# A change to a kernel

A Trainium2 kernel in raw Bass for eight cores. Each change is traced through the code before it is run; then its result is given, and at the end why.

## The inputs

From the reference program:

~~~python
kernel_name = 'mk_seq_postln_d1_jaxref_1024_e19dae'
def setup_inputs(seed: int = 0):
    np.random.seed(seed)
    _w = jnp.asarray
    def _L0_attn_setup():
        import jax, jax.numpy as jnp
        import numpy as np
        B, T, D, H = (4, 8192, 1024, 16)
        EPS = 1e-05
        key = jax.random.key(seed)
        ks = jax.random.split(key, 10)
        s = 1.0 / np.sqrt(D)
        return {'x': jax.random.normal(ks[0], (B, T, D), jnp.float32), 'Wq': jax.random.normal(ks[1], (D, D), jnp.float32) * s, 'bq': jax.random.normal(ks[2], (D,), jnp.float32) * 0.01, 'Wk': jax.random.normal(ks[3], (D, D), jnp.float32) * s, 'bk': jax.random.normal(ks[4], (D,), jnp.float32) * 0.01, 'Wv': jax.random.normal(ks[5], (D, D), jnp.float32) * s, 'bv': jax.random.normal(ks[6], (D,), jnp.float32) * 0.01, 'Wh': jax.random.normal(ks[7], (D, D), jnp.float32) * s, 'bh': jax.random.normal(ks[8], (D,), jnp.float32) * 0.01, 'gamma': jnp.ones((D,), jnp.float32), 'beta': jnp.zeros((D,), jnp.float32)}
    _L0_attn_in = _L0_attn_setup()
    def _L0_ffn_setup():
        import jax, jax.numpy as jnp
        import numpy as np
        EPS = 1e-05
        def _quantize(W):
            gamma = jnp.mean(jnp.abs(W))
            return jnp.clip(jnp.round(W / (gamma + EPS)), -1.0, 1.0)
        key = jax.random.key(seed)
        k_x, k_w1, k_b1, k_w2, k_b2 = jax.random.split(key, 5)
        n_embd = 1024
        d_ff = 4 * n_embd
        B, S = (4, 4096)
        bound1 = 1.0 / np.sqrt(n_embd)
        bound2 = 1.0 / np.sqrt(d_ff)
        x = jax.random.normal(k_x, (B, S, n_embd), dtype=jnp.float32)
        W1 = jax.random.uniform(k_w1, (d_ff, n_embd), jnp.float32, -bound1, bound1)
        b1 = jax.random.uniform(k_b1, (d_ff,), jnp.float32, -bound1, bound1)
        W2 = jax.random.uniform(k_w2, (n_embd, d_ff), jnp.float32, -bound2, bound2)
        b2 = jax.random.uniform(k_b2, (n_embd,), jnp.float32, -bound2, bound2)
        return {'x': x, 'W1': W1, 'b1': b1, 'W2': W2, 'b2': b2}
    _L0_ffn_in = _L0_ffn_setup()
    _d = {
        "L0_attn_x": _L0_attn_in["x"],
        "L0_attn_Wq": _L0_attn_in["Wq"],
        "L0_attn_bq": _L0_attn_in["bq"],
        "L0_attn_Wk": _L0_attn_in["Wk"],
        "L0_attn_bk": _L0_attn_in["bk"],
        "L0_attn_Wv": _L0_attn_in["Wv"],
        "L0_attn_bv": _L0_attn_in["bv"],
        "L0_attn_Wh": _L0_attn_in["Wh"],
        "L0_attn_bh": _L0_attn_in["bh"],
        "L0_attn_gamma": _L0_attn_in["gamma"],
        "L0_attn_beta": _L0_attn_in["beta"],
        "L0_ffn_W1": _L0_ffn_in["W1"],
        "L0_ffn_b1": _L0_ffn_in["b1"],
        "L0_ffn_W2": _L0_ffn_in["W2"],
        "L0_ffn_b2": _L0_ffn_in["b2"],
    }
    _x0 = _d["L0_attn_x"]
    _d["L0_attn_x"] = jax.random.normal(jax.random.fold_in(jax.random.key(seed), 1), (32, 2048, 1024), dtype=_x0.dtype)
    del _x0
    return _d
~~~

## The kernel

This version passes the check below. Parts that the changes do not touch are left out, as marked.

~~~python
import contextlib
import numpy as np
import concourse.bass as bass
import concourse.mybir as mybir
from concourse.bass_utils import run_bass_kernel_spmd
F32 = mybir.dt.float32
BF16 = mybir.dt.bfloat16
F16 = mybir.dt.float16
F8 = mybir.dt.float8e4
AF = mybir.ActivationFunctionType
ALU = mybir.AluOpType
AX = mybir.AxisListType
P = 128
D = 1024
# ... lines 15 to 17 left out
FF = 4096
FCN = FF // P
EPS = 1e-5
NG = 16
XS = 256.0
XFW = 14 * 512
NR = 2
QW = 17 * P
WNAMES = ("WkT", "WvT", "WqT", "WhT")
BIAS = ("bk", "bv", "bq", "bh")
def build_nc(B, T):
    TPB = T // P
    NT = B * TPB
    NP = NT // 2
# ... lines 32 to 37 stand in the diff
    ident_d = nc.dram_tensor("ident", [P, P], F32, kind="ExternalInput").ap()
    w_d = {}
    for nm, shp in [("WqT", [D, D]), ("bq", [D]), ("WkT", [D, D]), ("bk", [D]),
                    ("WvT", [D, D]), ("bv", [D]), ("WhT", [D, D]), ("bh", [D]),
                    ("gamma", [D]), ("beta", [D]),
                    ("W1T", [D, FF]), ("b1", [FF]), ("W2T", [FF, D]), ("b2", [D])]:
        w_d[nm] = nc.dram_tensor(nm, shp, F32, kind="ExternalInput").ap()
    out_d = nc.dram_tensor("out", [B, T, D], F32, kind="ExternalOutput").ap()
    x2_d = nc.dram_tensor("x2scr", [B, T, D], F32, kind="Internal").ap()
# ... lines 47 to 52 stand in the diff
        return dram[b, r:r + P, :]
    def w1_tile(t):
        return w_d["W1T"][(t // 4) * P:(t // 4 + 1) * P, (t % 4) * 1024:(t % 4 + 1) * 1024]
    def w2_tile(t):
        return w_d["W2T"][t * P:(t + 1) * P, :]
    with contextlib.ExitStack() as es:
        def place(at, tensors):
            made = []
            for name, shape, dt, size in tensors:
                made.append(nc.alloc_sbuf_tensor_at(name, [P] + shape, dt, offset=at))
                at += (size + 63) // 64 * 64
            assert at <= nc.sbuf_usable_end, at - nc.sbuf_usable_end
            return made, at
        base = (nc.sbuf_base + 63) // 64 * 64
        (id32, ones32, ones16, b1c, sm, st_r, st_b, st_e, bnst, mv, gcol, bt, gc, m6, m6r, sel), base = place(
            base, [
                ("id32", [P], F32, 512), ("ones32", [P], F32, 512), ("ones16", [P], BF16, 256),
                ("b1c", [FCN], F32, 128), ("sm", [152], F32, 608), ("st_r", [NT], F32, 4 * NT),
                ("st_b", [NT], F32, 4 * NT), ("st_e", [NT], F32, 4 * NT), ("bnst", [2, 12], F32, 96),
                ("mv", [2, 8], F32, 64), ("gcol", [2 * FCN], F32, 256),
                ("bt", [DC, 2], F32, 64), ("gc", [DC], F32, 32), ("m6", [6], F32, 24), ("m6r", [6], F32, 24),
                ("sel", [8], F32, 32)])
        (WF, aXT, BROW, HR, KB0, KB1, KB2, VB0, VB1, VB2, aT), abase = place(base, [
            ("WF", [2, 7, 2, 4, 512], BF16, 114688), ("aXT", [56, P], F16, 14336), ("BROW", [2, 1024], BF16, 4096),
            ("HR", [1024], BF16, 2048)] + [(f"KB{i}", [1024], F32, 4096) for i in range(3)]
            + [(f"VB{i}", [1024], F32, 4096) for i in range(3)] + [("aT", [512], F32, 2048)])
        KB, VB = (KB0, KB1, KB2), (VB0, VB1, VB2)
        (aSTG, XA, XB, EK0, EK1, V160, V161, AST, GW), _ = place(abase, [
            ("aSTG", [14, 512], F16, 14336), ("XA", [1024], F32, 4096), ("XB", [1024], F32, 4096),
            ("EK0", [2048], BF16, 4096), ("EK1", [2048], BF16, 4096), ("V160", [2048], BF16, 4096),
            ("V161", [2048], BF16, 4096), ("AST", [2, 1024], BF16, 4096), ("GW", [1024], F32, 4096)])
        EK, V16 = (EK0, EK1), (V160, V161)
        (WL0, WL1), _ = place(abase + 14336 + 8192, [("WL0", [2, 1024], F32, 8192), ("WL1", [2, 1024], F32, 8192)])
# ... lines 86 to 112 stand in the diff
        P_V = es.enter_context(nc.psum_tensor("P_V", [P, 1024], F32))
        P_A = es.enter_context(nc.psum_tensor("P_A", [P, 512], F32))
        P_SP = es.enter_context(nc.psum_tensor("P_SP", [P, 512], F32))
        P_T = es.enter_context(nc.psum_tensor("P_T", [P, 1024], F32))
        BX = (P_K[:, 0:512], P_V[:, 512:1024])
        BY = (P_K[:, 512:1024], P_A[:, :])
        BZ = (P_V[:, 0:512], P_SP[:, :])
        P_O = (P_K, P_V)
        X_P, Y_P, Z_P = (P_A, P_SP), P_T[:, 0:512], P_T[:, 512:1024]
        d_c0, d_c1, d_c2, d_b1 = sem("d_c0"), sem("d_c1"), sem("d_c2"), sem("d_b1")
# ... lines 123 to 129 stand in the diff
        d_out = (sem("d_out0"), sem("d_out1"))
        v_const, pe_br, v_brow = sem("v_const"), sem("pe_br"), sem("v_brow")
        s_ws, v_wcomb, s_whi, v_wf = sem("s_ws"), sem("v_wcomb"), sem("s_whi"), sem("v_wf")
        v_var, s_std, v_stat, s_xh = sem("v_var"), sem("s_std"), sem("v_stat"), sem("s_xh")
        v_acomb, s_ahi, v_alo = sem("v_acomb"), sem("s_ahi"), sem("v_alo")
        pe_2, pe_5, pe_7 = ((sem("pe_2a"), sem("pe_2b")), (sem("pe_5a"), sem("pe_5b")), (sem("pe_7a"), sem("pe_7b")))
        pe_3, pe_4 = (sem("pe_3a"), sem("pe_3b")), (sem("pe_4a"), sem("pe_4b"))
        pe_1, pe_6 = (sem("pe_1a"), sem("pe_1b")), (sem("pe_6a"), sem("pe_6b"))
        s_n1, s_n2, s_n3 = ((sem("s_n1a"), sem("s_n1b")), (sem("s_n2a"), sem("s_n2b")), (sem("s_n3a"), sem("s_n3b")))
        v_q11, v_q22 = (sem("v_q11a"), sem("v_q11b")), (sem("v_q22a"), sem("v_q22b"))
        v_q12, s_c21 = (sem("v_q12a"), sem("v_q12b")), (sem("s_c21a"), sem("s_c21b"))
        v_sub, s_exp, s_ehi, v_elo = sem("v_sub"), sem("s_exp"), sem("s_ehi"), sem("v_elo")
        v_vp, s_vhi, v_vlo, pe_a, v_asb = sem("v_vp"), sem("s_vhi"), sem("v_vlo"), sem("pe_a"), sem("v_asb")
# ... lines 143 to 150 stand in the diff
                                                           sem("pe_p7"), sem("pe_p3"), sem("pe_p4"))
        s_1, s_2, s_3, s_h1, s_h21, s_h22 = (sem("s_1"), sem("s_2"), sem("s_3"), sem("s_h1"), sem("s_h21"),
                                             sem("s_h22"))
        v_c11, v_c22, v_c12, v_ring, v_store = sem("v_c11"), sem("v_c22"), sem("v_c12"), sem("v_ring"), sem("v_store")
        pe_ring, pe_end, pe_most = sem("pe_ring"), sem("pe_end"), sem("pe_most")
        d_res, g_b2 = (sem("d_res0"), sem("d_res1")), sem("g_b2")
        v_r2, v_var3, s_std3, v_o = sem("v_r2"), sem("v_var3"), sem("s_std3"), sem("v_o")
# ... lines 158 to 160 left out
        GT0 = 112
        c128 = sm[:, 144:146]
        negc = sm[:, 146:148]
# ... lines 164 to 173 left out
        F_P1, F_P2, F_P3, F_P4, F_P5, F_P6, F_P7 = range(7)
        FORMS = (F_P5, F_P1, F_P6, F_P7, F_P3, F_P2, F_P4)
        FPOS = {F_P1: 0, F_P2: 1, F_P6: 2, F_P5: 3, F_P7: 4, F_P3: 5, F_P4: 6}
# ... lines 177 to 189 stand in the diff
                         allow_slow_non_contiguous=True).then_inc(d_c1, 16)
            sp.dma_start(out=bt[:, :, 0:1], in_=w_d["beta"].rearrange("(c p one) -> p c one", p=P, one=1),
                         allow_slow_non_contiguous=True).then_inc(d_c2, 16)
            sp.dma_start(out=b1c[:, :], in_=w_d["b1"].rearrange("(c p) -> p c", p=P),
# ... lines 194 to 205 left out
            def q_in(p, u):
                m = 2 * p + 1 - (1 - u)
                sp.wait_ge(d_qst[u], 16 * (p + 1))
                if m >= 2:
                    sp.wait_ge(pe_y, m - 1)
                sp.dma_start_transpose(out=QT[u][:, :, :], in_=q_d[m]).then_inc(d_qt[u], 16)
# ... lines 212 to 214 left out
            for n in range(2 * NP):
# ... lines 216 to 220 left out
                if ps == 1 and p >= 1:
                    q_in(p - 1, 0)
                if n + 1 < 2 * NP:
                    aforms_in(n + 1, 1)
# ... lines 225 to 263 stand in the diff
                    forms_out(2 * s + 3)
        def gpsimd_program(g):
            def x_in(q):
                if q >= 1:
                    g.wait_ge(v_alo, 7 * q)
                g.dma_start(out=XA[:, :], in_=rows(x_d, 2 * q)).then_inc(d_xa, 16)
# ... lines 270 to 290 left out
            for p in range(NP):
                for t in range(GPP * p, GPP * (p + 1)):
# ... lines 293 to 298 left out
                    if t == GPP * p and p >= 2 and (p - 1) % PPB == 0:
                        b = (p - 1) // PPB - 1
                        g.wait_ge(v_asb, b + 1)
                        g.dma_start(out=a_d[b], in_=AST[:, :, :].rearrange("p a b -> p (a b)")).then_inc(d_ast, 16)
            g.wait_ge(v_asb, B)
            g.dma_start(out=a_d[B - 1], in_=AST[:, :, :].rearrange("p a b -> p (a b)")).then_inc(d_ast, 16)
            bias_in(2)
            for i in range(8, 16):
                w_in(i)
# ... lines 308 to 327 stand in the diff
                        if m == 0:
                            g.wait_ge(v_wf, 7 * 16)
                            g.wait_ge(pe_br, 16)
                        if m >= 4:
                            g.wait_ge(d_x2st[m % 4], 16 * (m // 4))
# ... lines 333 to 345 stand in the diff
                if e >= 2:
                    g.wait_ge(d_out[e % 2], 16 * (e // 2))
                g.dma_start(out=RES[e % 2][:, :], in_=rows(x2_d, tile_of(s, hi, sub))).then_inc(d_res[e % 2], 16)
                g.wait_ge(d_res[e % 2], 16 * (e // 2 + 1))
                g.tensor_tensor(out=RES[e % 2][:, :], in0=RES[e % 2][:, :], in1=b2b[:, :],
                                op=ALU.add).then_inc(g_b2, 1)
                if e >= 1:
                    s1, hi1, sub1 = (e - 1) // 4, ((e - 1) // 2) % 2, (e - 1) % 2
# ... lines 354 to 360 left out
        def vector_program(v):
# ... lines 362 to 402 left out
            def aforms(q):
                xal, xah, xbl, xbh = XA[:, 0:512], XA[:, 512:1024], XB[:, 0:512], XB[:, 512:1024]
# ... lines 405 to 506 left out
            def copy_A(b):
# ... lines 508 to 510 left out
                for lo in range(2):
                    for e in range(2):
# ... lines 513 to 518 left out
                        else:
                            ins = v.scalar_tensor_tensor(out=dst[1], in0=src, scalar=1.0 / XS, in1=dst[0],
# ... lines 521 to 536 left out
            for p in range(NP + 1):
                live, prev, ahead = p < NP, p >= 1, p + 2 < NP
# ... lines 539 to 586 left out
            v.tensor_scalar(out=st_e[:, :], in0=st_e[:, :], scalar1=EPS, scalar2=None, op0=ALU.mult)
            v.tensor_tensor(out=hc16[:, 4, :], in0=st_r[:, :], in1=hc16[:, 3, :], op=ALU.subtract)
            v.scalar_tensor_tensor(out=hc16[:, 1, :], in0=st_b[:, :], scalar=-1.0, in1=hc16[:, 0, :],
                                   op0=ALU.mult, op1=ALU.subtract)
# ... lines 591 to 596 stand in the diff
                v.tensor_scalar(out=c_rcp(u), in0=c_rcp(u), scalar1=st_r[:, t:t + 1], scalar2=None, op0=ALU.mult)
                v.drain()
                v.tensor_tensor(out=heads(qb[:, :]), in0=heads(qb[:, :]), in1=per_head(c_rcp(u)),
                                op=ALU.mult).then_inc(v_qn, 1)
# ... lines 601 to 626 left out
            def z_end(p, u):
                v.wait_ge(s_std2, 2 * p + u + 1)
                v.reciprocal(out=mv[:, u, 3:4], in_=mv[:, u, 2:3])
# ... lines 630 to 635 stand in the diff
                if live:
                    c11(0, n)
                if prev:
# ... lines 639 to 647 left out
                if last:
                    z_end(p - 2, 0)
# ... lines 650 to 655 stand in the diff
                    c22(0, n)
                    c22(1, n)
# ... lines 658 to 664 left out
                if prev:
                    sm_qlo(p - 1, 1)
                    z_res(p - 1, 1)
# ... lines 668 to 710 stand in the diff
                        F_P3: xb[:, 512:1024], F_P2: xa[:, 512:1024], F_P4: xa[:, 512:1024]}[f]
# ... lines 712 to 719 stand in the diff
                    v.tensor_tensor(out=xa[:, 0:512], in0=xb[:, 512:1024], in1=T1B[:, :],
                                    op=ALU.subtract).then_inc(v_comb, 1)
                if f == F_P7:
                    v.tensor_tensor(out=xb[:, 0:512], in0=xb[:, 512:1024], in1=xb[:, 0:512],
                                    op=ALU.subtract).then_inc(v_comb, 1)
# ... lines 725 to 727 left out
            def form_lo(n, k):
                f = FORMS[k]
                v.wait_ge(s_fhi, 7 * n + k + 1)
                v.scalar_tensor_tensor(out=STG[:, 2 * f + 1, :], in0=form_src(f), scalar=XS,
                                       in1=STG[:, 2 * f, :], op0=ALU.mult, op1=ALU.subtract).then_inc(v_flo, 1)
                v.drain()
# ... lines 734 to 746 stand in the diff
                v.wait_ge(g_b2, e + 1)
                if hi == 0 and sub == 1:
                    v.wait_ge(pe_ring, NG * (s + 1))
                else:
                    v.wait_ge(pe_end, 3 * s + 1 + hi * (1 + sub))
                v.tensor_tensor(out=r[:, :], in0=r[:, :], in1=P_O[sub][:, :], op=ALU.add).then_inc(v_r2, 1)
# ... lines 753 to 809 left out
        def scalar_program(a):
# ... lines 811 to 906 left out
            for p in range(NP + 1):
                live, prev, ahead = p < NP, p >= 1, p + 2 < NP
# ... lines 909 to 956 left out
            def sqrt2(p, u):
                t = tile_no(p, u)
                a.wait_ge(v_var2, 2 * p + u + 1)
                a.activation(out=mv[:, u, 2:3], in_=mv[:, u, 1:2], func=AF.Sqrt, bias=st_e[:, t:t + 1],
                             scale=1.0).then_inc(s_std2, 1)
            def x2(p, u):
                m = 2 * p + u
# ... lines 964 to 969 stand in the diff
                if live:
                    keep1(0, NP + p)
                if prev:
# ... lines 973 to 993 left out
                if live:
                    c21(1, NP + p)
                if prev:
# ... lines 997 to 1018 stand in the diff
                    xp = X_P[n % 2]
                    hc = HC[:, n % 2, :, :]
# ... lines 1021 to 1023 left out
                    a.copy(out=SNAP[:, 0, :], in_=xp[:, 0:256]).then_inc(s_1, 1)
# ... lines 1025 to 1035 left out
                    a.activation(out=hc[:, 3, :], in_=hc[:, 3, :], func=AF.Relu, bias=b1c[:, NG + g:NG + g + 1],
                                 scale=1.0 / XS).then_inc(s_h22, 1)
# ... lines 1038 to 1040 left out
                    a.activation(out=hc[:, 2, :], in_=xp[:, 0:256], func=AF.Relu, bias=b1c[:, NG + g:NG + g + 1],
                                 scale=1.0 / XS).then_inc(s_h21, 1)
                    a.wait_ge(v_c12, n + 1)
                    a.activation(out=hc[:, 0:2, :], in_=hc[:, 0:2, :], func=AF.Relu, bias=b1c[:, g:g + 1],
                                 scale=1.0 / XS).then_inc(s_h1, 1)
                for e in range(4 * s, 4 * s + (4 if s == NSUP - 1 else 3)):
                    sqrt3(e)
        def tensor_program(pe):
            def bias_row(i):
# ... lines 1050 to 1056 left out
                for c in range(2):
                    for nh in range(2):
                        ins = pe.matmul(out=P_T[0:m, nh * 512:(nh + 1) * 512],
# ... lines 1060 to 1062 left out
                if kc == 3:
                    pe.wait_ge(d_br, 16 * (w + 1))
                    for nh in range(2):
                        ins = pe.matmul(out=P_T[0:m, nh * 512:(nh + 1) * 512],
# ... lines 1067 to 1073 left out
            def product(s, f, bank, start, stop):
                for kc in range(4):
                    for xp, wp in ((0, 0), (1, 0), (0, 1)):
                        ins = pe.matmul(out=bank, lhsT=aXT[:, (2 * FPOS[f] + xp) * 4 + kc, :],
# ... lines 1078 to 1080 left out
            def outer_A(p, u):
# ... lines 1082 to 1087 left out
                for h in range(H):
                    hp = (h % 2) * 64
                    for pi, (lo, ro) in enumerate(((0, 0), (1024, 0), (0, 1024))):
                        ins = pe.matmul(out=P_T[hp:hp + 64, (h // 2) * 64:(h // 2) * 64 + 64],
# ... lines 1092 to 1095 left out
                                        tile_position=(0, hp), skip_group_check=True)
                ins.then_inc(pe_a, 1)
            def q_times_A(p, u):
# ... lines 1099 to 1106 stand in the diff
                              rhs=HR[:, nh * 512:(nh + 1) * 512], start=True, stop=False, skip_group_check=True)
# ... lines 1108 to 1114 stand in the diff
            for i in range(8):
                bias_row(i)
            for n in range(2 * NP):
                ps, p = n // NP, n % NP
                if ps == 1 and p == 0:
                    outer_A(NP - 1, 0)
# ... lines 1121 to 1126 stand in the diff
                    biased = not (plain and s == 1)
                    if p == 0:
                        pe.wait_ge(v_wf, 28 * (2 * ps + s + 1))
                        pe.wait_ge(v_brow, 2 * ps + s + 1)
# ... lines 1131 to 1158 left out
                for s in range(2):
# ... lines 1160 to 1163 left out
                    product(s, F_P4, BX[s], False, True).then_inc(pe_4[s], 1)
                for s in range(2):
                    pe.wait_ge(v_q22[s], n + 1)
                    product(s, F_P3, BZ[s], False, True).then_inc(pe_3[s], 1)
                if not plain and p >= 1:
                    outer_A(p - 1, 1)
# ... lines 1170 to 1178 stand in the diff
                        ins = pe.matmul(out=out[:, 0:256], lhsT=W1F[:, f, kc, g * 128:(g + 1) * 128],
                                        rhs=XT[:, (2 * f + part) * 4 + kc, :],
                                        start=start and kc == 0 and part == 0,
                                        stop=stop and kc == 3 and part == 1, skip_group_check=True)
                ins.then_inc(done, 1)
            def second_lo(s, g, frm, to):
# ... lines 1185 to 1189 left out
                for m in range(frm, to):
# ... lines 1191 to 1193 left out
                    ins = pe.matmul(out=P_O[sub][:, nh * 512:(nh + 1) * 512],
# ... lines 1195 to 1202 left out
            def second_hi(s, sub, frm, to):
# ... lines 1204 to 1207 left out
                for m in range(frm, to):
                    g, ft, part, nh = m // 8, m // 4 % 2, m // 2 % 2, m % 2
                    ins = pe.matmul(out=P_O[sub][:, nh * 512:(nh + 1) * 512],
# ... lines 1211 to 1215 left out
                    if m == 95 and sub == 1:
                        ins.then_inc(pe_most, 1)
                    if m == 127:
                        ins.then_inc(pe_end, 1)
            def second(s, g, frm, to):
                if g >= 2:
# ... lines 1222 to 1234 stand in the diff
                    if n >= 1:
                        pe.wait_ge(v_c11, n)
                    product(F_P2, g, Y_P, True, True, pe_p2)
# ... lines 1238 to 1255 left out
        with nc.Block() as block:
            @block.sync
            def _(h):
                sync_program(h)
            @block.gpsimd
            def _(h):
                gpsimd_program(h)
            @block.vector
            def _(h):
                vector_program(h)
            @block.scalar
            def _(h):
                scalar_program(h)
            @block.tensor
            def _(h):
# ... lines 1271 to 1301 left out
~~~

## The check

Each version is built for the chip and then run in the instruction-level simulator with its race detector on. The run must end, and the outputs must be finite and agree with the reference within bounds. A version can fail by a data race, a semaphore race, a deadlock, NaN or inf, wrong values, a read of memory that it has not written, or a refusal by the build. The simulator fills memory that was never written with NaN and refuses most reads of bytes that still belong to an earlier tile. The race detector takes semaphore waits and drains, with what follows from them, as order. Queue order serves between TensorE's matmuls and transposes, except in the row-tile case below; on another engine it does not order a compute instruction's write after an earlier compute instruction's read, whatever the distance. It also counts as data races, when nothing orders them, two engines on one PSUM bank and 32-partition quadrant, reads included; two matmuls from different row tiles of one tiling mode into one bank and quadrant; and two Pool instructions in which different Q7 cores both read or both write the same 16 partitions, the cores being counted from each operand's start partition. A wait on an engine's compute instruction covers its earlier compute instructions. Most reads of SBUF or PSUM bytes last written under another tensor's name are refused, padding included.

## Change 1, to the kernel above

~~~diff
--- before.py
+++ after.py
@@ -32,6 +32,7 @@
     PPB = TPB // 2
     NSUP = NT // 4
     GPP = 2 * FCN // NP
+    QPP = FCN // NP
     assert T % 512 == 0 and 2 * FCN == GPP * NP
     nc = bass.Bass("TRN2", target_bir_lowering=False)
     x_d = nc.dram_tensor("x", [B, T, D], F32, kind="ExternalInput").ap()
@@ -47,6 +48,8 @@
     aform_d = nc.dram_tensor("aform", [NP, P, XFW], F16, kind="Internal").ap()
     xform_d = nc.dram_tensor("xform", [NT // 2, P, XFW], F16, kind="Internal").ap()
     a_d = nc.dram_tensor("ascr", [B, P, 2048], BF16, kind="Internal").ap()
+    w1f_d = nc.dram_tensor("w1fscr", [4, P, 7, 4, 512], F8, kind="Internal").ap()
+    w2q_d = nc.dram_tensor("w2qscr", [FCN, P, 1024], F8, kind="Internal").ap()
     q_d = nc.dram_tensor("qscr", [NT, P, QW], BF16, kind="Internal").ap()
     def rows(dram, i):
         b, r = i // TPB, (i % TPB) * P
@@ -86,27 +89,28 @@
         (WS0,), _ = place(abase - 2048 - 4096 * 6, [("WS0", [2, 1024], F32, 8192)])
         (WS1,), _ = place(abase - 2048 - 4096 * 3, [("WS1", [2, 1024], F32, 8192)])
         WL, WS = (WL0, WL1), (WS0, WS1)
-        (A0, A1, Q160, Q161, QT0, QT1, XR0, XR1, XR2, XR3, hc16), _ = place(abase, [
-            ("A0", [2, 1024], BF16, 4096), ("A1", [2, 1024], BF16, 4096), ("Q160", [QW], BF16, 2 * QW),
+        (A0, Q160, Q161, QT0, QT1, XR0, XR1, XR2, XR3, hc16, QI, QO), _ = place(abase, [
+            ("A0", [2, 1024], BF16, 4096), ("Q160", [QW], BF16, 2 * QW),
             ("Q161", [QW], BF16, 2 * QW), ("QT0", [QW // P, P], BF16, 2 * QW), ("QT1", [QW // P, P], BF16, 2 * QW)]
-            + [(f"XR{i}", [1024], F32, 4096) for i in range(4)] + [("hc16", [6, NT], BF16, 12 * NT)])
-        A_sb, Q16, QT, XR = (A0, A1), (Q160, Q161), (QT0, QT1), (XR0, XR1, XR2, XR3)
+            + [(f"XR{i}", [1024], F32, 4096) for i in range(4)] + [("hc16", [6, NT], BF16, 12 * NT),
+               ("QI", [2, 512], F32, 4096), ("QO", [8, 512], F8, 4096)])
+        (QLT,), _ = place(abase - 2048, [("QLT", [2, 512], BF16, 2048)])
+        Q16, QT, XR = (Q160, Q161), (QT0, QT1), (XR0, XR1, XR2, XR3)
         (BR,), _ = place(abase - 2048 - 4096 * 4, [("BR", [1024], F32, 4096)])
         (R16,), _ = place(abase - 2048 - 4096, [("R16", [2, 1024], BF16, 4096)])
-        (W1F, W2Q, HST, RING, XT, STG, XN0, XN1, RES0, RES1, SNAP, HC, T1B, b2b), _ = place(base, [
+        (W1F, W2Q, XT, STG, SNAP, HC, RING, HST, XN0, XN1, RES0, RES1, T1B, b2b), _ = place(base, [
             ("W1F", [7, 4, 2048], F8, 57344), ("W2Q", [FCN, 1024], F8, 32768),
-            ("HST", [NG, 2, 2, 256], BF16, 32768), ("RING", [NR, 2, 2, 256], BF16, NR * 2048),
             ("XT", [56, 256], F16, 28672), ("STG", [14, 512], F16, 14336),
+            ("SNAP", [3, 256], F32, 3072), ("HC", [2, 4, 256], F32, 8192),
+            ("RING", [NR, 2, 2, 256], BF16, NR * 2048), ("HST", [NG, 2, 2, 256], BF16, 32768),
             ("XN0", [1024], F32, 4096), ("XN1", [1024], F32, 4096),
             ("RES0", [1024], F32, 4096), ("RES1", [1024], F32, 4096),
-            ("SNAP", [3, 256], F32, 3072), ("HC", [2, 4, 256], F32, 8192),
             ("T1B", [512], F32, 2048), ("b2b", [1024], F32, 4096)])
         XN, RES = (XN0, XN1), (RES0, RES1)
-        qbase = base + 57344 + 32768
-        (QL0, QL1, QL2, QL3, QLT, QA21), _ = place(qbase, [
-            ("QL0", [2048], F32, 8192), ("QL1", [2048], F32, 8192), ("QL2", [2048], F32, 8192),
-            ("QL3", [2048], F32, 8192), ("QLT", [2, 2048], BF16, 8192), ("QA21", [2048], F8, 2048)])
-        QL = (QL0, QL1, QL2, QL3)
+        (STG1, IX0, IX1, IX2, IX3, IT), _ = place(base + 57344, [
+            ("STG1", [14, 512], F16, 14336)] + [(f"IX{i}", [1024], F32, 4096) for i in range(4)]
+            + [("IT", [512], F32, 2048)])
+        IX, ISTG = ((IX0, IX1), (IX2, IX3)), (STG, STG1)
         def sem(name):
             return es.enter_context(nc.semaphore(name))
         P_K = es.enter_context(nc.psum_tensor("P_K", [P, 1024], F32))
@@ -123,7 +127,7 @@
         d_xa, d_xb, d_gw, d_br = sem("d_xa"), sem("d_xb"), sem("d_gw"), sem("d_br")
         d_wl = (sem("d_wl0"), sem("d_wl1"))
         d_aform, d_axt = sem("d_aform"), (sem("d_axt0"), sem("d_axt1"), sem("d_axt2"))
-        d_ast, d_ald = sem("d_ast"), (sem("d_ald0"), sem("d_ald1"))
+        d_ast, d_ald = sem("d_ast"), sem("d_ald")
         d_xr = (sem("d_xr0"), sem("d_xr1"), sem("d_xr2"), sem("d_xr3"))
         d_qst, d_qt = (sem("d_qst0"), sem("d_qst1")), (sem("d_qt0"), sem("d_qt1"))
         d_x2st = (sem("d_x2st0"), sem("d_x2st1"), sem("d_x2st2"), sem("d_x2st3"))
@@ -143,8 +147,10 @@
         v_qn, pe_y, v_z0, v_zy = sem("v_qn"), sem("pe_y"), sem("v_z0"), sem("v_zy")
         v_var2, s_std2, v_fin, s_x2 = sem("v_var2"), sem("s_std2"), sem("v_fin"), sem("s_x2")
         s_gabs, v_gs, v_hc = sem("s_gabs"), sem("v_gs"), sem("v_hc")
-        pe_gt, v_q, d_b2 = sem("pe_gt"), sem("v_q"), sem("d_b2")
-        d_q = (sem("d_q0"), sem("d_q1"), sem("d_q2"), sem("d_q3"))
+        pe_gt, v_thr, d_b2 = sem("pe_gt"), sem("v_thr"), sem("d_b2")
+        d_qi, v_qi, v_qo, d_qo = sem("d_qi"), sem("v_qi"), sem("v_qo"), sem("d_qo")
+        d_w1 = (sem("d_w10"), sem("d_w11"), sem("d_w12"), sem("d_w13"))
+        d_w2, d_form1, d_ix = sem("d_w2"), sem("d_form1"), (sem("d_ix0"), sem("d_ix1"))
         d_xn, d_form, d_xt = (sem("d_xn0"), sem("d_xn1")), sem("d_form"), (sem("d_xt0"), sem("d_xt1"))
         v_comb, s_fhi, v_flo = sem("v_comb"), sem("s_fhi"), sem("v_flo")
         pe_p1, pe_p2, pe_p6, pe_p5, pe_p7, pe_p3, pe_p4 = (sem("pe_p1"), sem("pe_p2"), sem("pe_p6"), sem("pe_p5"),
@@ -177,13 +183,15 @@
         XGRP = ((0, 2), (2, 5), (5, 7))
         def tile_of(s, hi, sub):
             return 4 * s + 2 * sub + hi
-        def quant_load(n):
-            if n < 16:
-                k, i = n // 4, n % 4
-                return w_d["W1T"][(k + 4 * (i // 2)) * P:(k + 4 * (i // 2) + 1) * P,
-                                  (i % 2) * 2048:(i % 2 + 1) * 2048]
-            c = 2 * (n - 16)
-            return w_d["W2T"][c * P:(c + 2) * P, :].rearrange("(c p) d -> p c d", p=P)
+        def quant_src(t):
+            j, r = t // 4, t % 4
+            if r < 2:
+                k, cc = j // 4 + 4 * r, j % 4
+                return w_d["W1T"][k * P:(k + 1) * P, :].rearrange("p (h c) -> p h c", h=2)[
+                    :, :, cc * 512:(cc + 1) * 512]
+            return w_d["W2T"][(2 * j + r - 2) * P:(2 * j + r - 1) * P, :].rearrange("p (h c) -> p h c", h=2)
+        def quant_stores(t):
+            return 3 * (t // 4) + max(t % 4 - 1, 0)
         def sync_program(sp):
             sp.dma_start(out=id32[:], in_=ident_d).then_inc(d_c0, 16)
             sp.dma_start(out=gc[:, :], in_=w_d["gamma"].rearrange("(c p) -> p c", p=P),
@@ -225,39 +233,53 @@
                     aforms_in(n + 1, 2)
                 if ps == 1 and p >= 1:
                     q_in(p - 1, 1)
-            for u in range(2):
-                q_in(NP - 1, u)
-            for i in range(4):
-                sp.wait_ge(d_x2st[i], 16 * (NT // 4))
-            for n in range(32):
-                if n >= 4:
-                    sp.wait_ge(v_q, n - 3)
-                dst = QL[n % 4][:, :] if n < 16 else QL[n % 4][:, :].rearrange("p (c d) -> p c d", c=2)
-                sp.dma_start(out=dst, in_=quant_load(n)).then_inc(d_q[n % 4], 16)
-            sp.wait_ge(v_q, 32)
-            sp.dma_start(out=b2b[:, :], in_=w_d["b2"].unsqueeze(0).broadcast_to([P, D])).then_inc(d_b2, 16)
             def tokens_in(n):
-                if n >= 1:
+                if n >= 2:
                     sp.wait_ge(v_flo, 7 * n)
                 for u in range(2):
-                    sp.dma_start(out=XN[u][:, :], in_=rows(x2_d, 2 * n + u)).then_inc(d_xn[u], 16)
+                    dst = IX[n][u] if n < 2 else XN[u]
+                    sp.dma_start(out=dst[:, :], in_=rows(x2_d, 2 * n + u)).then_inc((d_ix if n == 1 else d_xn)[u], 16)
             def forms_out(n):
                 sp.wait_ge(v_flo, 7 * (n + 1))
-                sp.dma_start(out=xform_d[n], in_=STG[:, :, :].rearrange("p a b -> p (a b)")).then_inc(d_form, 16)
+                stg = ISTG[n] if n < 2 else STG
+                sp.dma_start(out=xform_d[n], in_=stg[:, :, :].rearrange("p a b -> p (a b)")).then_inc(
+                    d_form1 if n == 1 else d_form, 16)
             def forms_in(s):
                 for u in range(2):
-                    sp.wait_ge(d_form, 16 * (2 * s + u + 1))
+                    if s == 0:
+                        sp.wait_ge((d_form, d_form1)[u], 16)
+                    else:
+                        sp.wait_ge(d_form, 16 * (2 * s + u))
                     if u == 0 and s >= 1:
                         sp.wait_ge(pe_p4, NG * s)
                     sp.dma_start_transpose(out=XT[:, :, u * 128:(u + 1) * 128],
                                            in_=xform_d[2 * s + u]).then_inc(d_xt[u], 16)
-            for n in range(2):
-                tokens_in(n)
-                forms_out(n)
+            for sl in range(2):
+                sp.wait_ge(pe_3[sl], 2 * NP)
+                sp.wait_ge(pe_4[sl], 2 * NP)
+            for i in range(4):
+                sp.wait_ge(d_x2st[i], 16)
+            tokens_in(0)
+            tokens_in(1)
+            sp.wait_ge(d_qo, 16 * quant_stores(2 * FCN))
+            for cc in range(4):
+                sp.dma_start(out=W1F[:, :, :, cc * 512:(cc + 1) * 512], in_=w1f_d[cc]).then_inc(d_w1[cc], 16)
+            for u in range(2):
+                q_in(NP - 1, u)
+            forms_out(0)
+            forms_out(1)
+            forms_in(0)
+            for c in range(4):
+                sp.dma_start(out=W2Q[:, 8 * c:8 * c + 8, :],
+                             in_=w2q_d[8 * c:8 * c + 8].rearrange("c p d -> p c d")).then_inc(d_w2, 16)
+            for i in range(4):
+                sp.wait_ge(d_x2st[i], 16 * (NT // 4))
+            sp.dma_start(out=b2b[:, :], in_=w_d["b2"].unsqueeze(0).broadcast_to([P, D])).then_inc(d_b2, 16)
             for s in range(NSUP):
                 if s + 1 < NSUP:
                     tokens_in(2 * s + 2)
-                forms_in(s)
+                if s >= 1:
+                    forms_in(s)
                 if s + 1 < NSUP:
                     forms_out(2 * s + 2)
                     tokens_in(2 * s + 3)
@@ -308,20 +330,39 @@
                 if i == 13:
                     bias_in(3)
             def a_in(b):
-                if b >= 2:
-                    g.wait_ge(pe_y, TPB * (b - 1))
-                g.dma_start(out=A_sb[b % 2][:, :, :].rearrange("p a b -> p (a b)"),
-                            in_=a_d[b]).then_inc(d_ald[b % 2], 16)
+                if b >= 1:
+                    g.wait_ge(pe_y, TPB * b)
+                g.dma_start(out=A0[:, :, :].rearrange("p a b -> p (a b)"), in_=a_d[b]).then_inc(d_ald, 16)
+            def quant_in(t):
+                if t >= 1:
+                    g.wait_ge(v_qi, t)
+                g.dma_start(out=QI[:, :, :], in_=quant_src(t)).then_inc(d_qi, 16)
+            def quant_out(t):
+                j, r = t // 4, t % 4
+                if r >= 1:
+                    g.wait_ge(v_qo, quant_stores(t) + 1)
+                if r == 1:
+                    g.dma_start(out=w1f_d[j % 4][:, :, j // 4, :], in_=QO[:, 0:7, :]).then_inc(d_qo, 16)
+                if r >= 2:
+                    g.dma_start(out=w2q_d[2 * j + r - 2].rearrange("p (h c) -> p h c", h=2),
+                                in_=QO[:, 2 * r - 4:2 * r - 2, :]).then_inc(d_qo, 16)
+            def quant_step(t):
+                quant_out(t)
+                if t + 1 < 2 * FCN:
+                    quant_in(t + 1)
             def x2_out(p, u):
                 m = 2 * p + u
                 g.wait_ge(s_x2, m + 1)
                 g.dma_start(out=rows(x2_d, tile_no(p, u)), in_=XR[m % 4][:, :]).then_inc(d_x2st[m % 4], 16)
             g.wait_ge(d_ast, 16 * B)
-            for b in range(min(2, B)):
-                a_in(b)
+            g.wait_ge(s_ws, 16)
+            g.wait_ge(pe_br, 16)
+            g.wait_ge(s_gabs, 2 * FCN)
+            a_in(0)
+            quant_in(0)
             for p in range(NP + 2):
-                if p >= 2 and (p - 2) % PPB == 0 and p - 2 >= PPB and (p - 2) // PPB + 1 < B:
-                    a_in((p - 2) // PPB + 1)
+                if p >= 2 + PPB and (p - 2) % PPB == 0 and (p - 2) // PPB < B:
+                    a_in((p - 2) // PPB)
                 if 1 <= p <= NP:
                     for u in range(2):
                         m = 2 * (p - 1) + u
@@ -333,13 +374,18 @@
                         g.dma_start(out=XR[m % 4][:, :], in_=rows(x_d, tile_no(p - 1, u))).then_inc(d_xr[m % 4], 16)
                 if p >= 2:
                     x2_out(p - 2, 0)
+                if p < NP:
+                    for t in range(2 * QPP * p, 2 * QPP * p + QPP):
+                        quant_step(t)
                 if 1 <= p <= NP:
                     for u in range(2):
                         g.wait_ge(v_elo, 2 * (NP + p - 1) + u + 1)
                         g.dma_start(out=q_d[2 * (p - 1) + u], in_=Q16[u][:, :]).then_inc(d_qst[u], 16)
+                if p < NP:
+                    for t in range(2 * QPP * p + QPP, 2 * QPP * (p + 1)):
+                        quant_step(t)
                 if p >= 2:
                     x2_out(p - 2, 1)
-            g.wait_ge(v_q, 32)
             g.wait_ge(d_b2, 16)
             for e in range(NT):
                 s, hi, sub = e // 4, (e // 2) % 2, e % 2
@@ -591,6 +637,49 @@
             v.tensor_copy(out=hc16[:, 5, :], in_=hc16[:, 3, :])
             v.tensor_copy(out=hc16[:, 2, :], in_=hc16[:, 0, :]).then_inc(v_hc, 1)
             v.drain()
+            v.wait_ge(s_gabs, 2 * FCN)
+            for w in range(2):
+                ins = v.reduce_sum(out=sm[:, GT0 + w:GT0 + w + 1], in_=gcol[:, w * FCN:(w + 1) * FCN], axis=AX.X)
+            ins.then_inc(v_gs, 1)
+            v.wait_ge(pe_gt, 1)
+            v.tensor_scalar(out=c128, in0=P_T[:, 0:2], scalar1=0.5 / (FF * D), scalar2=0.5 * EPS,
+                            op0=ALU.mult, op1=ALU.add).then_inc(v_thr, 1)
+            v.drain()
+            v.tensor_scalar(out=negc, in0=c128, scalar1=-1.0, scalar2=None, op0=ALU.mult)
+            v.drain()
+            def ternary(dst, h, w):
+                v.tensor_scalar(out=QLT[:, h, :], in0=QI[:, h, :], scalar1=negc[:, w:w + 1], scalar2=None,
+                                op0=ALU.is_lt)
+                v.drain()
+                return v.scalar_tensor_tensor(out=dst, in0=QI[:, h, :], scalar=c128[:, w:w + 1], in1=QLT[:, h, :],
+                                              op0=ALU.is_gt, op1=ALU.subtract, saturate=False)
+            def quant(t):
+                r = t % 4
+                v.wait_ge(d_qi, 16 * (t + 1))
+                if r != 1:
+                    v.wait_ge(d_qo, 16 * quant_stores(t))
+                if r == 0:
+                    ternary(QO[:, F_P1, :], 0, 0)
+                    ternary(QO[:, 7, :], 1, 0).then_inc(v_qi, 1)
+                if r == 1:
+                    a11, a12, a21, a22 = QO[:, F_P1, :], QO[:, F_P2, :], QO[:, 7, :], QO[:, F_P4, :]
+                    ternary(a12, 0, 0)
+                    ternary(a22, 1, 0).then_inc(v_qi, 1)
+                    v.drain()
+                    v.tensor_tensor(out=QO[:, F_P5, :], in0=a21, in1=a22, op=ALU.add, saturate=False)
+                    v.tensor_tensor(out=QO[:, F_P7, :], in0=a11, in1=a21, op=ALU.subtract, saturate=False)
+                    v.drain()
+                    v.tensor_tensor(out=QO[:, F_P6, :], in0=QO[:, F_P5, :], in1=a11, op=ALU.subtract, saturate=False)
+                    v.drain()
+                    v.tensor_tensor(out=QO[:, F_P3, :], in0=a12, in1=QO[:, F_P6, :], op=ALU.subtract, saturate=False)
+                    v.drain()
+                    v.engine_nop().then_inc(v_qo, 1)
+                if r >= 2:
+                    ternary(QO[:, 2 * r - 4, :], 0, 1)
+                    ternary(QO[:, 2 * r - 3, :], 1, 1).then_inc(v_qi, 1)
+                    v.drain()
+                    v.engine_nop().then_inc(v_qo, 1)
+                v.drain()
             def sm_q(p, u):
                 qb = buf(KB, NP + p, u)
                 t = tile_no(p, u)
@@ -630,6 +719,32 @@
                 v.drain()
                 v.scalar_tensor_tensor(out=mv[:, u, 4:5], in0=mv[:, u, 0:1], scalar=-1.0, in1=mv[:, u, 3:4],
                                        op0=ALU.mult, op1=ALU.mult).then_inc(v_fin, 1)
+            def first_lo(i, k, f, src):
+                v.wait_ge(s_fhi, 7 * i + k + 1)
+                v.scalar_tensor_tensor(out=ISTG[i][:, 2 * f + 1, :], in0=src, scalar=XS, in1=ISTG[i][:, 2 * f, :],
+                                       op0=ALU.mult, op1=ALU.subtract).then_inc(v_flo, 1)
+            def first_forms(i):
+                xa, xb = IX[i]
+                xal, xah, xbl, xbh = xa[:, 0:512], xa[:, 512:1024], xb[:, 0:512], xb[:, 512:1024]
+                for u in range(2):
+                    v.wait_ge((d_xn, d_ix)[i][u], 16)
+                v.tensor_tensor(out=IT[:, :], in0=xbl, in1=xal, op=ALU.subtract).then_inc(v_comb, 1)
+                v.drain()
+                v.tensor_tensor(out=xbl, in0=xbh, in1=xbl, op=ALU.subtract).then_inc(v_comb, 1)
+                v.drain()
+                first_lo(i, 0, F_P5, IT[:, :])
+                first_lo(i, 1, F_P1, xal)
+                v.drain()
+                v.tensor_tensor(out=xal, in0=xbh, in1=IT[:, :], op=ALU.subtract).then_inc(v_comb, 1)
+                first_lo(i, 2, F_P7, xbl)
+                first_lo(i, 3, F_P2, xah)
+                v.drain()
+                v.tensor_tensor(out=xah, in0=xah, in1=xal, op=ALU.subtract).then_inc(v_comb, 1)
+                first_lo(i, 4, F_P3, xbh)
+                first_lo(i, 5, F_P6, xal)
+                v.drain()
+                first_lo(i, 6, F_P4, xah)
+                v.drain()
             for p in range(NP + 2):
                 live, prev, last = p < NP, 1 <= p <= NP, p >= 2
                 n = NP + p
@@ -650,6 +765,10 @@
                 if prev:
                     sm_qlo(p - 1, 0)
                     z_res(p - 1, 0)
+                if live:
+                    for t in range(2 * QPP * p, 2 * QPP * p + QPP):
+                        quant(t)
+                if prev:
                     sm_max(n - 1, 1)
                     sm_sub(n - 1, 1)
                 if live:
@@ -668,43 +787,12 @@
                 if live:
                     c12(0, n)
                     c12(1, n)
-                v.drain()
-            v.wait_ge(s_gabs, 2 * FCN)
-            for w in range(2):
-                ins = v.reduce_sum(out=sm[:, GT0 + w:GT0 + w + 1], in_=gcol[:, w * FCN:(w + 1) * FCN], axis=AX.X)
-            ins.then_inc(v_gs, 1)
-            v.drain()
-            v.wait_ge(pe_gt, 1)
-            v.tensor_scalar(out=c128, in0=P_SP[:, 0:2], scalar1=0.5 / (FF * D), scalar2=0.5 * EPS,
-                            op0=ALU.mult, op1=ALU.add)
-            v.drain()
-            v.tensor_scalar(out=negc, in0=c128, scalar1=-1.0, scalar2=None, op0=ALU.mult)
-            v.drain()
-            def ternary(n, wi, dst):
-                v.wait_ge(d_q[n % 4], 16 * (n // 4 + 1))
-                v.tensor_scalar(out=QLT[:, n % 2, :], in0=QL[n % 4][:, :], scalar1=negc[:, wi:wi + 1], scalar2=None,
-                                op0=ALU.is_lt)
-                v.drain()
-                v.scalar_tensor_tensor(out=dst, in0=QL[n % 4][:, :], scalar=c128[:, wi:wi + 1], in1=QLT[:, n % 2, :],
-                                       op0=ALU.is_gt, op1=ALU.subtract, saturate=False).then_inc(v_q, 1)
-            for k in range(4):
-                a11, a12, a22 = W1F[:, F_P1, k, :], W1F[:, F_P2, k, :], W1F[:, F_P4, k, :]
-                s4, s1, s2, s3 = W1F[:, F_P3, k, :], W1F[:, F_P5, k, :], W1F[:, F_P6, k, :], W1F[:, F_P7, k, :]
-                ternary(4 * k, 0, a11)
-                ternary(4 * k + 1, 0, QA21[:, :])
-                ternary(4 * k + 2, 0, a12)
-                ternary(4 * k + 3, 0, a22)
-                v.drain()
-                v.tensor_tensor(out=s1, in0=QA21[:, :], in1=a22, op=ALU.add, saturate=False)
-                v.tensor_tensor(out=s3, in0=a11, in1=QA21[:, :], op=ALU.subtract, saturate=False)
-                v.drain()
-                v.tensor_tensor(out=s2, in0=s1, in1=a11, op=ALU.subtract, saturate=False)
-                v.drain()
-                v.tensor_tensor(out=s4, in0=a12, in1=s2, op=ALU.subtract, saturate=False)
-            for n in range(16, 32):
-                c = 2 * (n - 16)
-                ternary(n, 1, W2Q[:, c:c + 2, :].rearrange("p c d -> p (c d)"))
-            v.drain()
+                    for t in range(2 * QPP * p + QPP, 2 * QPP * (p + 1)):
+                        quant(t)
+                v.drain()
+                if p == NP - 1:
+                    for i in range(2):
+                        first_forms(i)
             xa, xb = XN0, XN1
             def form_src(f):
                 return {F_P5: T1B[:, :], F_P1: xa[:, 0:512], F_P6: xa[:, 0:512], F_P7: xb[:, 0:512],
@@ -712,8 +800,8 @@
             def combine(n, k):
                 f = FORMS[k]
                 if f == F_P5:
-                    v.wait_ge(d_xn[0], 16 * (n + 1))
-                    v.wait_ge(d_xn[1], 16 * (n + 1))
+                    v.wait_ge(d_xn[0], 16 * n)
+                    v.wait_ge(d_xn[1], 16 * n)
                     v.tensor_tensor(out=T1B[:, :], in0=xb[:, 0:512], in1=xa[:, 0:512],
                                     op=ALU.subtract).then_inc(v_comb, 1)
                 if f == F_P6:
@@ -734,13 +822,10 @@
             def make_form(n, k):
                 if k >= 1:
                     form_lo(n, k - 1)
-                elif n >= 1:
-                    v.wait_ge(d_form, 16 * n)
+                else:
+                    v.wait_ge(d_form, 16 * (n - 1))
                 if k < 7:
                     combine(n, k)
-            for n in range(2):
-                for k in range(8):
-                    make_form(n, k)
             def finish_sum(e):
                 s, hi, sub = e // 4, (e // 2) % 2, e % 2
                 r = RES[e % 2]
@@ -964,6 +1049,13 @@
                 a.wait_ge(v_fin, m + 1)
                 a.activation(out=XR[m % 4][:, :], in_=XR[m % 4][:, :], func=AF.Identity, bias=mv[:, u, 4:5],
                              scale=mv[:, u, 3:4]).then_inc(s_x2, 1)
+            def first_hi(i):
+                xa, xb = IX[i]
+                xal, xah, xbl, xbh = xa[:, 0:512], xa[:, 512:1024], xb[:, 0:512], xb[:, 512:1024]
+                for f, src, sums in ((F_P5, IT[:, :], 1), (F_P1, xal, 1), (F_P7, xbl, 2), (F_P2, xah, 2),
+                                     (F_P3, xbh, 2), (F_P6, xal, 3), (F_P4, xah, 4)):
+                    a.wait_ge(v_comb, 4 * i + sums)
+                    a.activation(out=ISTG[i][:, 2 * f, :], in_=src, func=AF.Copy, scale=XS).then_inc(s_fhi, 1)
             a.wait_ge(v_hc, 1)
             for p in range(NP + 2):
                 live, prev, last = p < NP, 1 <= p <= NP, p >= 2
@@ -997,22 +1089,22 @@
                     q_hi(p - 1, 1)
                 if last:
                     x2(p - 2, 1)
+                if p == NP - 1:
+                    for i in range(2):
+                        first_hi(i)
             def form_hi(n, k):
                 f = FORMS[k]
                 src = {F_P5: T1B[:, :], F_P1: XN0[:, 0:512], F_P6: XN0[:, 0:512], F_P7: XN1[:, 0:512],
                        F_P3: XN1[:, 512:1024], F_P2: XN0[:, 512:1024], F_P4: XN0[:, 512:1024]}[f]
                 a.wait_ge(v_comb, 4 * n + (1, 1, 2, 3, 3, 3, 4)[k])
-                if k == 0 and n >= 1:
-                    a.wait_ge(d_form, 16 * n)
+                if k == 0:
+                    a.wait_ge(d_form, 16 * (n - 1))
                 a.activation(out=STG[:, 2 * f, :], in_=src, func=AF.Copy, scale=XS).then_inc(s_fhi, 1)
             def sqrt3(e):
                 a.wait_ge(v_var3, e + 1)
                 a.activation(out=mv[:, e % 2, 2:3], in_=mv[:, e % 2, 1:2], func=AF.Sqrt, bias=epsc,
                              scale=1.0).then_inc(s_std3, 1)
             a.wait_ge(d_b1, 16)
-            for n in range(2):
-                for k in range(7):
-                    form_hi(n, k)
             for s in range(NSUP):
                 for g in range(NG):
                     n = s * NG + g
@@ -1099,8 +1191,10 @@
                 m = 2 * p + u
                 b = p // PPB
                 pe.wait_ge(d_qt[u], 16 * (p + 1))
-                pe.wait_ge(d_ald[b % 2], 16 * (b // 2 + 1))
-                if m >= 1:
+                pe.wait_ge(d_ald, 16 * (b + 1))
+                if m == 0:
+                    pe.wait_ge(v_thr, 1)
+                else:
                     pe.wait_ge(v_zy, m)
                 for nh in range(2):
                     pe.matmul(out=P_T[:, nh * 512:(nh + 1) * 512], lhsT=QT[u][:, 16, :],
@@ -1108,7 +1202,7 @@
                 for c in range(DC):
                     for lo, ro in ((0, 0), (1, 0), (0, 1)):
                         ins = pe.matmul(out=P_T[:, c * 128:(c + 1) * 128], lhsT=QT[u][:, 8 * lo + c, :],
-                                        rhs=A_sb[b % 2][:, ro, c * 128:c * 128 + 128],
+                                        rhs=A0[:, ro, c * 128:c * 128 + 128],
                                         start=False, stop=c % 4 == 3 and ro == 1, skip_group_check=True)
                 ins.then_inc(pe_y, 1)
             pe.wait_ge(v_const, 1)
@@ -1121,6 +1215,10 @@
                     outer_A(NP - 1, 1)
                     for i in range(8, 16):
                         bias_row(i)
+                    pe.wait_ge(v_gs, 1)
+                    pe.wait_ge(v_brow, 4)
+                    pe.matmul(out=P_T[:, 0:2], lhsT=ones32[:, :], rhs=sm[:, GT0:GT0 + 2], start=True,
+                              stop=True).then_inc(pe_gt, 1)
                 plain = ps == 1
                 pe.wait_ge(d_axt[0], 16 * (n + 1))
                 for s in range(2):
@@ -1170,9 +1268,6 @@
             for p in (NP - 2, NP - 1):
                 for u in range(2):
                     q_times_A(p, u)
-            pe.wait_ge(v_gs, 1)
-            pe.matmul(out=P_SP[:, 0:2], lhsT=ones32[:, :], rhs=sm[:, GT0:GT0 + 2], start=True,
-                      stop=True).then_inc(pe_gt, 1)
             def product(f, g, out, start, stop, done):
                 for kc in range(4):
                     for part in range(2):
@@ -1222,13 +1317,17 @@
                     second_lo(s, g - 2, frm, to)
                 elif s >= 1:
                     second_hi(s - 1, 1, 96 + 16 * g + frm, 96 + 16 * g + to)
-            pe.wait_ge(v_q, 32)
+            pe.wait_ge(v_zy, NT)
             for s in range(NSUP):
                 for u in range(2):
                     pe.wait_ge(d_xt[u], 16 * (s + 1))
                 for g in range(NG):
                     n = s * NG + g
                     xp = X_P[n % 2]
+                    if s == 0 and g % 4 == 0:
+                        pe.wait_ge(d_w1[g // 4], 16)
+                    if n == 2:
+                        pe.wait_ge(d_w2, 16 * 4)
                     if n >= 2:
                         pe.wait_ge(s_h21, n - 1)
                     product(F_P1, g, xp, True, False, pe_p1)
~~~

### Trace

1. Diff, hunk by hunk.
   - Setup: QPP = FCN // NP; new DRAM scratch w1f_d and w2q_d.
   - SBUF: A1 goes; QI, QO, QLT, STG1, IX0-3 and IT come; the FFN layout is reordered and the QL buffers go.
   - Semaphores: v_q, d_q and the d_ald pair go; v_thr, d_qi, v_qi, v_qo, d_qo, d_w1, d_w2, d_form1, d_ix and a single d_ald come.
   - Sync: new loads and stores, with q_in(NP-1) moved later.
   - Pool queue: quant_in/quant_out, and one A0 buffer.
   - Vector: threshold before the second pass, quant(t) inside it, first_forms at p == NP-1.
   - Scalar: first_hi. Form waits are shifted.
   - Tensor: the threshold matmul moves to P_T; new v_thr, v_zy, d_w1 and d_w2 waits.

2. Sizes. Eight cores share batch 32, so B=4, T=2048, NT=64, NP=32, PPB=8, QPP=1. Relative to base: WF 0..114688, aXT to 129024, BROW to 133120, HR to 135168, KB to 147456, VB to 159744, aT to 161792 = abase. In the second-pass set, hc16 ends at 200448, QI at 204544 and QO at 208640. The unchanged set with aSTG, eight 4096s and GW ends at 161792 + 14336 + 32768 = 208896, which is larger and already fits. The FFN set ends at 203776. Space holds.

3. Who held the new bytes?
   - QI (200448..204544) lies on AST and the last 256 bytes of WL1. Pool waits `d_ast` 64, `s_ws` 16 and `pe_br` 16 before `quant_in(0)`. The WL1 readers themselves are left out; those waits name the scalar and tensor users.
   - QO (204544..208640) lies on AST's tail and GW. Vector waits `s_gabs` 64, and its first QO write follows d_qi, which follows d_ast.
   - QLT covers aT; the form-splitting code for aT is mostly left out, but the v_alo/s_ahi names belong to the first pass.

4. Quantisation content. t=0: j=0, r=0 reads W1T rows of k=0 in both halves, columns 0..511: a11 to slot 0, a21 to slot 7. t=1: k=4 gives a12 to slot 1 and a22 to slot 3. These are the same quarters as the old `quant_load`. The sums P5, P7, P6, P3 use the old formulas, with drains between. The store of `QO[:, 0:7]` goes to `w1f_d[j % 4][:, :, j // 4, :]`, and W1F reads back by cc, in the same order. t=63: j=15, r=3 gives chunk 31 of W2 and slots 2 and 3. Correct.

5. Quantisation handshakes. quant_stores gives 0,0,1,2 then 3 for t=0..4, and 48 at 64. Vector waits d_qo 16*quant_stores(t) except at r=1, where r=0 already covered it. Pool stores only after `v_qo` reaches quant_stores(t)+1. So one store and one load are in flight at a time, and d_qi and d_qo values are unambiguous. The r=1 and r>=2 paths drain before `v.engine_nop().then_inc(v_qo, 1)`. QI is refilled after v_qi t, counted on the second ternary's last read.

6. Can the loop deadlock? In trip p vector's quant(2p) needs the load issued by Pool's quant_step(2p-1) in trip p-1, which needs only vector's trip p-1. quant(2p+1) needs quant_step(2p), behind x2_out(p-2, 0), whose s_x2 needs `z_end(p-2, 0)`, early in vector's trip p. XR loads come before that on Pool. Middle trip p=10: a_in(1) waits pe_y 16, tiles 0..15, finished in tensor trip 9. Tensor's tile 16 then waits d_ald 32. No cycle appears.

7. Threshold. Vector posts v_gs after v_hc; tensor, after bias rows 8..15, waits v_gs and `v_brow` 4, then writes P_T[:, 0:2]. Would v_brow 4 be posted before vector waits pe_gt? Its place is left out; scalar's weight work precedes its v_hc wait, so weight preparation comes before. The first q_times_A waits v_thr, so the PSUM read is ordered against the next P_T write. c128 and negc (sm 144..147) now live through the pass; the other sm columns are left out, and no printed line writes these.

8. End of pass two. Sync waits pe_3 and pe_4 at 64, so all products reading WF, aXT and BROW are done; then IX (71680..88064 with STG1 and IT exactly under W2Q) may be written. Does moving q_in(NP-1) behind `sp.wait_ge(d_qo, 16 * quant_stores(2 * FCN))` hang? quant_step(63) is in Pool trip 31, before q_out(31), and quant(63) in vector trip 31. It needs nothing from q_in(31). first_forms waits d_xn and d_ix, issued before that wait; scalar's first_hi follows its trip 31. pe_y 62, for q_in(31, 1), comes from tile 61 after the loop, served by q_in(30). That closes. The mapping of tile_no is left out; rows 0..3 need the four x2 stores m=0..3.

9. First forms. v_comb counts are 1 IT, 2 xbl, 3 xal, 4 xah; scalar's sums are 1,1,2,2,2,3,4 in the vector order of forms. xal is overwritten after s_fhi 2 plus a drain, and xah after s_fhi 4 plus a drain. For i=1, IT is rewritten after scalar's read. STG writes follow v_comb, hence tokens_in, hence pe_3. Ordered.

10. Later counts. d_form: store 0 gives 16, store 2 gives 32, store 3 gives 48. Form n=2 waits 16, n=3 waits 32; forms_in(1) waits 32 and 48. d_xn: n=2 is the second increment, 16*2. v_flo 14 starts tokens_in(2). All agree.

11. Overwrites in the FFN set. W2Q loads follow forms_in(0), whose d_form1 wait ends the STG1 read, and v_flo 14 ends the IX and IT reads. b2b covers hc16 and QI; it follows all d_x2st and d_qo. XN covers QT1 and XR, also after d_x2st. SNAP, HC, RING and HST cover HR, KB, VB, A0, Q16 and QT; their writers follow pe_p products, behind `pe.wait_ge(v_zy, NT)`. Y_P and Z_P in P_T are covered by the same wait. d_w1[g // 4] matches columns g*128, and d_w2 64 at n == 2 precedes `second` with g >= 2.

12. Operands. The ternary shapes are [128,512], with [128,1] scalars and fp8 output as in the old form. Pool DMAs move fp8 to fp8 without cast. All transposes stay on the SP queue; the Trainium skill names only transposes on different streams as the corruption case.

13. Weighing. No printed line yields a fault. The riskiest new access is the token load into IX over WF during the second pass's tail, closed by `sp.wait_ge(pe_3[sl], 2 * NP)` with pe_4. The remaining doubt is in left-out lines: sm columns and WL1 readers. The forecast is a pass.

Verdict before the run: it passes the check (chance of passing: 80 in 100).

### Result

The version passed the check. It also gave the right result on a Trainium2 chip.

## Why change 1 passed

A near version failed with a data race:

~~~text
RaceCondition: Single-core race (core 0)
WRITE(HC_109) without proper synchronization with prior op READ(XR1_89) that updates d_x2st1 to 256, but this WRITE only waited on d_x2st1 >= 240. The prior op is SDMA packets on SWDGE queue 0 (qPoolDynamic) engines 0,1,2,3,4,5,6,7,8,9,10,11,12,13,14,15 (#473 on engine 0).
Prior Instruction I-2025 :  PL DMACopy out=[dt.float32@x2scr_set+7864320:[[1024, 128], [1, 1024]]] in=[dt.float32@XR1_89_set:[[1024, 128], [1, 1024]]] queue=qPoolDynamic mode=Copy oob_is_err=True cce_op=AluOpType.bypass single_packet=False ant_dge_precooked=False  update:S[d_x2st1]+=16
[cut]
~~~

From that version to this one:

~~~diff
--- before.py
+++ after.py
@@ -99,11 +99,11 @@
         (BR,), _ = place(abase - 2048 - 4096 * 4, [("BR", [1024], F32, 4096)])
         (R16,), _ = place(abase - 2048 - 4096, [("R16", [2, 1024], BF16, 4096)])
-        (W1F, W2Q, XT, STG, HST, RING, XN0, XN1, RES0, RES1, SNAP, HC, T1B, b2b), _ = place(base, [
+        (W1F, W2Q, XT, STG, SNAP, HC, RING, HST, XN0, XN1, RES0, RES1, T1B, b2b), _ = place(base, [
             ("W1F", [7, 4, 2048], F8, 57344), ("W2Q", [FCN, 1024], F8, 32768),
             ("XT", [56, 256], F16, 28672), ("STG", [14, 512], F16, 14336),
-            ("HST", [NG, 2, 2, 256], BF16, 32768), ("RING", [NR, 2, 2, 256], BF16, NR * 2048),
+            ("SNAP", [3, 256], F32, 3072), ("HC", [2, 4, 256], F32, 8192),
+            ("RING", [NR, 2, 2, 256], BF16, NR * 2048), ("HST", [NG, 2, 2, 256], BF16, 32768),
             ("XN0", [1024], F32, 4096), ("XN1", [1024], F32, 4096),
             ("RES0", [1024], F32, 4096), ("RES1", [1024], F32, 4096),
-            ("SNAP", [3, 256], F32, 3072), ("HC", [2, 4, 256], F32, 8192),
             ("T1B", [512], F32, 2048), ("b2b", [1024], F32, 4096)])
         XN, RES = (XN0, XN1), (RES0, RES1)
~~~

The weak place is the start of the feed-forward phase. Tensor formerly began behind `pe.wait_ge(v_q, 32)`, and the quantisations counted there read loads issued after every x2 store had been waited for. It now begins behind `pe.wait_ge(v_zy, NT)`, which orders the reads and writes of the query and attention buffers but not the final stores that read XR.

In the near layout, HC spans base+189440..197632 and overlaps XR1 (187392..191488). The last XR1 store, m=61, raises `d_x2st1` to 256. The HC write was ordered only with 240, the value `g.wait_ge(d_x2st[m % 4], 16 * (m // 4))` gives for m=61 before the reload. The message names this pair; the writing engine is not printed.

The passing line places `("SNAP", [3, 256], F32, 3072), ("HC", [2, 4, 256], F32, 8192)` at 133120..144384, over HR and KB. RING and HST end at 181248, before XR0 at 183296, and their old users precede `v_zy` 64.

What still lies on XR is XN, RES and T1B. XN's loads and b2b's follow `sp.wait_ge(d_x2st[i], 16 * (NT // 4))`, that is 256; T1B and RES are written behind those loads.

The deciding rule, that a write over a DMA store's source must be synchronized with the store's read of it, comes from the message.

The trace in hindsight. The forecast was right. Step 11 decided it: it put SNAP, HC, RING and HST off XR and behind `v_zy` 64, and XN behind the x2 stores. It left out QLT under HST, and RES and T1B on XR. Step 13 ranked IX over WF as riskiest; the near run shows that HC over XR1 broke instead.

Step 1 lists QLT among the new buffers; the diff shows it was there before, as [2, 2048], and is moved and cut to [2, 512]. Step 2's "eight 4096s and GW" is false: the eight include GW; the total 208896 is right. Step 3's "QI lies on AST and the last 256 bytes of WL1" misses V161, 196608..200704, whose last 256 bytes QI also covers.

Steps 3, 6, 7 and 8 rested partly on left-out lines: WL1 readers, trip placement, `v_brow`, `tile_no`. The pass and the chip result support them for these inputs.

To carry over. When a change replaces a wait that also covered earlier DMA stores, recompute the byte ranges of the next phase's buffers, and check that the first writer of each buffer over a store's source follows that store's full semaphore count.
